# Splitting the per-pair expert weight copies between the Scalar and Vector engines in the MoE loop

A Trainium2 kernel in raw Bass, reviewed for correctness before it was run.

## The reference

~~~python
import numpy as np
import jax
import jax.numpy as jnp
def _softmax(x, axis=-1):
    return jax.nn.softmax(x, axis=axis)
def _gelu(x):
    return jax.nn.gelu(x, approximate=True)
def _silu(x):
    return jax.nn.silu(x)
def _sigmoid(x):
    return jax.nn.sigmoid(x)
def _layernorm(x, axis=-1, eps=1e-05):
    m = jnp.mean(x, axis=axis, keepdims=True)
    v = jnp.var(x, axis=axis, keepdims=True)
    return (x - m) / jnp.sqrt(v + eps)
def _scatter_add(tgt, idx, src, axis=0):
    return tgt.at[idx].add(src)
def _segment_sum(src, seg, n):
    return jax.ops.segment_sum(src, seg, n)
kernel_name = 'mk_macaron_d1_jaxref_r8_19df3a'
def setup_inputs(seed: int=0):
    np.random.seed(seed)
    _w = jnp.asarray
    def _L0_attn_setup():
        import jax, jax.numpy as jnp
        import numpy as np
        EMBED = 256
        HEADS = 16
        HEAD_DIM = EMBED // HEADS
        CHUNK = 128
        BASE = 10000.0
        EPS = 1e-06
        def _alibi_log_decay(h):
            slopes = 2.0 ** (-8.0 * (jnp.arange(h, dtype=jnp.float32) + 1.0) / h)
            return -slopes
        def _lrpe_rotate(x):
            b, n, h, d = x.shape
            half = d // 2
            theta = BASE ** (-2.0 * jnp.arange(half, dtype=jnp.float32) / d)
            ang = jnp.arange(n, dtype=jnp.float32)[:, None] * theta[None, :]
            cos = jnp.cos(ang)[None, :, None, :]
            sin = jnp.sin(ang)[None, :, None, :]
            x1, x2 = (x[..., :half], x[..., half:])
            return jnp.concatenate([x1 * cos - x2 * sin, x1 * sin + x2 * cos], axis=-1)
        def _lightning_attn(q, k, v, log_lam):
            b, n, h, d = q.shape
            C = CHUNK
            nc = n // C
            qc = q.reshape(b, nc, C, h, d).transpose(1, 0, 2, 3, 4)
            kc = k.reshape(b, nc, C, h, d).transpose(1, 0, 2, 3, 4)
            vc = v.reshape(b, nc, C, h, d).transpose(1, 0, 2, 3, 4)
            i = jnp.arange(C, dtype=jnp.float32)
            diff = i[:, None] - i[None, :]
            D = jnp.where(diff[None] >= 0, jnp.exp(log_lam[:, None, None] * diff[None]), 0.0)
            decay_q = jnp.exp(log_lam[None, :] * (i[:, None] + 1.0))
            decay_k = jnp.exp(log_lam[None, :] * (C - 1.0 - i[:, None]))
            lam_C = jnp.exp(log_lam * C)
            def step(S, qkv):
                qi, ki, vi = qkv
                scores = jnp.einsum('bthd,bshd->bhts', qi, ki) * D[None]
                o_intra = jnp.einsum('bhts,bshd->bthd', scores, vi)
                o_inter = jnp.einsum('bthd,bhde->bthe', qi * decay_q[None, :, :, None], S)
                S_new = lam_C[None, :, None, None] * S + jnp.einsum('bshd,bshe->bhde', ki * decay_k[None, :, :, None], vi)
                return (S_new, o_intra + o_inter)
            S0 = jnp.zeros((b, h, d, d), q.dtype)
            _, o = jax.lax.scan(step, S0, (qc, kc, vc))
            return o.transpose(1, 0, 2, 3, 4).reshape(b, n, h, d)
        def _gated_group_rmsnorm(o, gate, weight):
            b, n, d = o.shape
            x = o * jax.nn.sigmoid(gate)
            xg = x.reshape(b, n, HEADS, HEAD_DIM)
            ms = jnp.mean(xg * xg, axis=-1, keepdims=True)
            xg = xg * jax.lax.rsqrt(ms + EPS)
            return xg.reshape(b, n, d) * weight
        key = jax.random.key(seed)
        ks = jax.random.split(key, 8)
        b, n, d = (2, 256, EMBED)
        std = 0.02
        return {'x': jax.random.normal(ks[0], (b, n, d), jnp.float32), 'Wq': jax.random.normal(ks[1], (d, d), jnp.float32) * std, 'Wk': jax.random.normal(ks[2], (d, d), jnp.float32) * std, 'Wv': jax.random.normal(ks[3], (d, d), jnp.float32) * std, 'Wo': jax.random.normal(ks[4], (d, d), jnp.float32) * std, 'Wg1': jax.random.normal(ks[5], (d, HEAD_DIM), jnp.float32) * std, 'Wg2': jax.random.normal(ks[6], (HEAD_DIM, d), jnp.float32) * std, 'norm_weight': jnp.ones((d,), jnp.float32)}
    _L0_attn_in = _L0_attn_setup()
    def _L0_ffn_setup():
        import jax, jax.numpy as jnp
        import numpy as np
        N_GROUP = 8
        TOPK_GROUP = 3
        TOP_K = 6
        ROUTED_SCALE = 1.0
        key = jax.random.key(seed)
        ks = jax.random.split(key, 8)
        B, S, H, I, E = (2, 256, 256, 128, 32)
        SI = 2 * I
        s = 0.02
        return {'hidden_states': jax.random.normal(ks[0], (B, S, H), jnp.float32), 'gate_weight': jax.random.normal(ks[1], (E, H), jnp.float32) * s, 'w1': jax.random.normal(ks[2], (E, I, H), jnp.float32) * s, 'w2': jax.random.normal(ks[3], (E, H, I), jnp.float32) * s, 'w3': jax.random.normal(ks[4], (E, I, H), jnp.float32) * s, 'sw1': jax.random.normal(ks[5], (SI, H), jnp.float32) * s, 'sw2': jax.random.normal(ks[6], (H, SI), jnp.float32) * s, 'sw3': jax.random.normal(ks[7], (SI, H), jnp.float32) * s}
    _L0_ffn_in = _L0_ffn_setup()
    _d = {'L0_attn_x': _L0_attn_in['x'], 'L0_attn_Wq': _L0_attn_in['Wq'], 'L0_attn_Wk': _L0_attn_in['Wk'], 'L0_attn_Wv': _L0_attn_in['Wv'], 'L0_attn_Wo': _L0_attn_in['Wo'], 'L0_attn_Wg1': _L0_attn_in['Wg1'], 'L0_attn_Wg2': _L0_attn_in['Wg2'], 'L0_attn_norm_weight': _L0_attn_in['norm_weight'], 'L0_ffn_gate_weight': _L0_ffn_in['gate_weight'], 'L0_ffn_w1': _L0_ffn_in['w1'], 'L0_ffn_w2': _L0_ffn_in['w2'], 'L0_ffn_w3': _L0_ffn_in['w3'], 'L0_ffn_sw1': _L0_ffn_in['sw1'], 'L0_ffn_sw2': _L0_ffn_in['sw2'], 'L0_ffn_sw3': _L0_ffn_in['sw3']}
    _x0 = _d['L0_attn_x']
    _d['L0_attn_x'] = jax.random.normal(jax.random.fold_in(jax.random.key(seed), 1), (2, 1024, 256), dtype=_x0.dtype)
    del _x0
    return _d
def reference(L0_attn_x, L0_attn_Wq, L0_attn_Wk, L0_attn_Wv, L0_attn_Wo, L0_attn_Wg1, L0_attn_Wg2, L0_attn_norm_weight, L0_ffn_gate_weight, L0_ffn_w1, L0_ffn_w2, L0_ffn_w3, L0_ffn_sw1, L0_ffn_sw2, L0_ffn_sw3):
    def _L0_attn_ref(x, Wq, Wk, Wv, Wo, Wg1, Wg2, norm_weight):
        import jax, jax.numpy as jnp
        import numpy as np
        EMBED = 256
        HEADS = 16
        HEAD_DIM = EMBED // HEADS
        CHUNK = 128
        BASE = 10000.0
        EPS = 1e-06
        def _alibi_log_decay(h):
            slopes = 2.0 ** (-8.0 * (jnp.arange(h, dtype=jnp.float32) + 1.0) / h)
            return -slopes
        def _lrpe_rotate(x):
            b, n, h, d = x.shape
            half = d // 2
            theta = BASE ** (-2.0 * jnp.arange(half, dtype=jnp.float32) / d)
            ang = jnp.arange(n, dtype=jnp.float32)[:, None] * theta[None, :]
            cos = jnp.cos(ang)[None, :, None, :]
            sin = jnp.sin(ang)[None, :, None, :]
            x1, x2 = (x[..., :half], x[..., half:])
            return jnp.concatenate([x1 * cos - x2 * sin, x1 * sin + x2 * cos], axis=-1)
        def _lightning_attn(q, k, v, log_lam):
            b, n, h, d = q.shape
            C = CHUNK
            nc = n // C
            qc = q.reshape(b, nc, C, h, d).transpose(1, 0, 2, 3, 4)
            kc = k.reshape(b, nc, C, h, d).transpose(1, 0, 2, 3, 4)
            vc = v.reshape(b, nc, C, h, d).transpose(1, 0, 2, 3, 4)
            i = jnp.arange(C, dtype=jnp.float32)
            diff = i[:, None] - i[None, :]
            D = jnp.where(diff[None] >= 0, jnp.exp(log_lam[:, None, None] * diff[None]), 0.0)
            decay_q = jnp.exp(log_lam[None, :] * (i[:, None] + 1.0))
            decay_k = jnp.exp(log_lam[None, :] * (C - 1.0 - i[:, None]))
            lam_C = jnp.exp(log_lam * C)
            def step(S, qkv):
                qi, ki, vi = qkv
                scores = jnp.einsum('bthd,bshd->bhts', qi, ki) * D[None]
                o_intra = jnp.einsum('bhts,bshd->bthd', scores, vi)
                o_inter = jnp.einsum('bthd,bhde->bthe', qi * decay_q[None, :, :, None], S)
                S_new = lam_C[None, :, None, None] * S + jnp.einsum('bshd,bshe->bhde', ki * decay_k[None, :, :, None], vi)
                return (S_new, o_intra + o_inter)
            S0 = jnp.zeros((b, h, d, d), q.dtype)
            _, o = jax.lax.scan(step, S0, (qc, kc, vc))
            return o.transpose(1, 0, 2, 3, 4).reshape(b, n, h, d)
        def _gated_group_rmsnorm(o, gate, weight):
            b, n, d = o.shape
            x = o * jax.nn.sigmoid(gate)
            xg = x.reshape(b, n, HEADS, HEAD_DIM)
            ms = jnp.mean(xg * xg, axis=-1, keepdims=True)
            xg = xg * jax.lax.rsqrt(ms + EPS)
            return xg.reshape(b, n, d) * weight
        b, n, d = x.shape
        q = (x @ Wq).reshape(b, n, HEADS, HEAD_DIM)
        k = (x @ Wk).reshape(b, n, HEADS, HEAD_DIM)
        v = (x @ Wv).reshape(b, n, HEADS, HEAD_DIM)
        q = jax.nn.silu(q)
        k = jax.nn.silu(k)
        q = _lrpe_rotate(q)
        k = _lrpe_rotate(k)
        log_lam = _alibi_log_decay(HEADS)
        o = _lightning_attn(q, k, v, log_lam).reshape(b, n, d)
        gate = x @ Wg1 @ Wg2
        o = _gated_group_rmsnorm(o, gate, norm_weight)
        return o @ Wo
    def _L0_ffn_ref(hidden_states, gate_weight, w1, w2, w3, sw1, sw2, sw3):
        import jax, jax.numpy as jnp
        import numpy as np
        N_GROUP = 8
        TOPK_GROUP = 3
        TOP_K = 6
        ROUTED_SCALE = 1.0
        B, S, H = hidden_states.shape
        x = hidden_states.reshape(-1, H)
        T = x.shape[0]
        E = gate_weight.shape[0]
        logits = x.astype(jnp.float32) @ gate_weight.astype(jnp.float32).T
        scores = jax.nn.softmax(logits, axis=-1)
        per_group = E // N_GROUP
        group_scores = scores.reshape(T, N_GROUP, per_group).max(axis=-1)
        _, group_idx = jax.lax.top_k(group_scores, TOPK_GROUP)
        group_mask = jax.nn.one_hot(group_idx, N_GROUP, dtype=scores.dtype).sum(axis=1)
        score_mask = jnp.repeat(group_mask, per_group, axis=1)
        tmp_scores = jnp.where(score_mask > 0, scores, 0.0)
        topk_weight, topk_idx = jax.lax.top_k(tmp_scores, TOP_K)
        topk_weight = topk_weight / (topk_weight.sum(axis=-1, keepdims=True) + 1e-20)
        topk_weight = topk_weight * ROUTED_SCALE
        combine = jnp.zeros((T, E), scores.dtype).at[jnp.arange(T)[:, None], topk_idx].add(topk_weight)
        def body(acc, ws):
            ew1, ew2, ew3, ce = ws
            h = jax.nn.silu(x @ ew1.T) * (x @ ew3.T)
            return (acc + ce[:, None] * (h @ ew2.T), None)
        y, _ = jax.lax.scan(body, jnp.zeros_like(x), (w1, w2, w3, combine.T))
        shared = jax.nn.silu(x @ sw1.T) * (x @ sw3.T) @ sw2.T
        return (y + shared).reshape(B, S, H)
    x = L0_attn_x
    x = x + 0.5 * _L0_ffn_ref(_layernorm(x, axis=-1), L0_ffn_gate_weight, L0_ffn_w1, L0_ffn_w2, L0_ffn_w3, L0_ffn_sw1, L0_ffn_sw2, L0_ffn_sw3)
    x = x + _L0_attn_ref(_layernorm(x, axis=-1), L0_attn_Wq, L0_attn_Wk, L0_attn_Wv, L0_attn_Wo, L0_attn_Wg1, L0_attn_Wg2, L0_attn_norm_weight)
    x = x + 0.5 * _L0_ffn_ref(_layernorm(x, axis=-1), L0_ffn_gate_weight, L0_ffn_w1, L0_ffn_w2, L0_ffn_w3, L0_ffn_sw1, L0_ffn_sw2, L0_ffn_sw3)
    return x
_drawn_inputs = setup_inputs
def setup_inputs(seed=0):
    import zlib
    import numpy as np
    out = dict(_drawn_inputs(seed))
    spreads = {'L0_attn_norm_weight': (1.0, 0.2)}
    factors = {'L0_attn_Wg1': 8.0,
     'L0_attn_Wg2': 8.0,
     'L0_ffn_gate_weight': 8.0,
     'L0_ffn_w1': 8.0,
     'L0_ffn_w2': 8.0,
     'L0_ffn_w3': 8.0,
     'L0_ffn_sw1': 3.466,
     'L0_ffn_sw2': 3.456,
     'L0_ffn_sw3': 3.446}
    for name, (base, spread) in spreads.items():
        noise = np.random.default_rng([zlib.crc32(name.encode()), seed]).standard_normal(out[name].shape)
        drawn = base * np.exp(spread * noise) if base else spread * noise
        out[name] = jnp.asarray(drawn.astype(out[name].dtype))
    for name, factor in factors.items():
        out[name] = (out[name] * factor).astype(out[name].dtype)
    return out
~~~

## The kernel before

This version passed the check below.

Parts that the change does not touch are left out, as marked.

~~~python
import itertools
import numpy as np
import concourse.bass as bass
from concourse import mybir
from contextlib import ExitStack
F32 = mybir.dt.float32
F16 = mybir.dt.float16
I32 = mybir.dt.int32
ALU = mybir.AluOpType
ACT = mybir.ActivationFunctionType
AX = mybir.AxisListType
P = 128
B, N, H = 2, 1024, 256
T = B * N
NT = T // P
KC = H // P
E, I = 32, 128
NG, TOPG, TOPK = 8, 3, 6
EG = E // NG
SI = 256
HEADS, HD = 16, 16
HC = P // HD
CH = N // P
ST = (T * TOPK + E * (P - 1)) // P
ST += ST % 2
NQ = ST // 2
NB = T * TOPK // P
NP = NB // 2
RR = 36
SPAN = (RR + 1) * P
LN_EPS, RMS_EPS = 1e-5, 1e-6
WE = KC * 2 * I
WG = EG * WE
RX = 8
EDGE = 8
EARLY_PAIRS, MAXIMA_AT = 14, 4
AHEAD = 4, 8
NEAR, NEARER = 3, 6
FILLS, FILL = 6, 8
EARLY = 2
GONE, DONE = 6, 7
REST = TOPK - EARLY
ADDS = REST + EARLY - 1
RY = 2
PACED = NQ - NT
RA = 2 * RY
KEEP = 28
RO = 4
PADG, PADE = 2 * NG - TOPG, E + 8 - TOPK
TB, KS = 512, SI // P
QKV = 3 * H
SLOT = 48
SPARE = 32
RB = 2
NOW, LATE = (0, 2), (1, 3)
# ... lines 56 to 63 left out
CONST, CONST_W = constant_layout()
OWN, OWN_W = CONST["odd"][0], CONST_W - CONST["odd"][0]
def begun(value):
    return not isinstance(value, int) or value > 0
def last_of(value, most):
    return min(value, most) if isinstance(value, int) else value
def hold(eng, sem, value, held):
    eng.wait_ge(sem, value)
# ... lines 72 to 86 left out
def program(nc, x_in, w13_in, w2_in, gate_in, sw13_in, sw2_in, wqkv_in, wg1_in, wg2_in, wo_in, nw_in,
            const_in, turn_in, out, table, y_table, columns_table):
    ctx = ExitStack()
    with ctx:
        def sb(name, shape, dt=F32):
            return ctx.enter_context(nc.sbuf_tensor(name, shape, dt))
        def sem(name):
            return ctx.enter_context(nc.semaphore(name))
        bank = [ctx.enter_context(nc.psum_tensor(f"bank{i}", [P, 512], F32)) for i in range(8)]
        x = sb("x", [P, NT * H])
        w13, w2 = sb("w13", [P, E * WE]), sb("w2", [P, E * H])
        const = sb("const", [P, OWN])
        gate = sb("gate", [P, KC * E])
        half, eps_ln = sb("half", [P, 2]), sb("eps_ln", [P, 2])
        held, low = sb("held", [P, NT * H]), sb("low", [P, NG - TOPG])
        def c(name, a=0, b=None):
            o, w = CONST[name]
            return const[:, o + a:o + (w if b is None else b)]
        ident = c("ident")
        s_c, s_big, s_shared = sem("s_c"), sem("s_big"), sem("s_shared")
        s_held, s_half, s_fill = sem("s_held"), sem("s_half"), sem("s_fill")
        s_again = [sem(f"s_again{n}") for n in range(T // TB)]
        s_rows, s_yst = [sem(f"s_rows{u}") for u in range(RX)], [sem(f"s_yst{u}") for u in range(RY)]
        e_xp, e_in, e_wc, e_h, e_s, e_g, e_gp, e_yp, e_y = (
            sem(f"e_{n}") for n in ("xp", "in", "wc", "h", "s", "g", "gp", "yp", "y"))
        ch, chp = Chain(nc.vector, sem("s_ch")), Chain(nc.gpsimd, sem("s_chp"))
        s_x = [sem(f"s_x{q}") for q in range(4)]
        def load_small(sp):
            sp.dma_start(const[:, :], const_in[:, 0:OWN]).then_inc(s_c, 16)
            sp.dma_start(gate[:, :], gate_in).then_inc(s_c, 16)
            xr = x_in.rearrange("(t p) h -> p t h", p=P)
            for q in range(4):
                a, b = q * NT // 4, (q + 1) * NT // 4
                sp.dma_start(x[:, a * H:b * H].rearrange("p (t h) -> p t h", h=H), xr[:, a:b, :]).then_inc(s_x[q], 16)
        def load_experts(sp):
            for g in range(NG):
                sp.dma_start(w13[:, g * WG:(g + 1) * WG], w13_in[:, g * WG:(g + 1) * WG]).then_inc(s_big, 16)
            for g in range(NG // 2):
                sp.dma_start(w2[:, g * WG:(g + 1) * WG], w2_in[:, g * WG:(g + 1) * WG]).then_inc(s_big, 16)
        N_BIG = NG + NG // 2
        spared = [part[:, i * H:(i + 1) * H] for part, n in ((w13, GONE * WE // H), (w2, GONE)) for i in range(n)]
        s_early = [sem(f"s_early{n}") for n in range(EARLY)]
        def inverse_root(chp, out, value, ready):
            n = out.shape[1]
            chp(nc.gpsimd.tensor_tensor(out, value, eps_ln[:, 0:n], ALU.add))
            nc.gpsimd.tensor_tensor(out, out, half[:, 0:n], ALU.pow).then_inc(ready, 1)
# ... lines 133 to 139 left out
        def ffn(f):
            with ExitStack() as mem:
                combine, share = (mem.enter_context(nc.sbuf_tensor(f"{n}_{f}", [P, NT * TOPK], dt))
                                  for n, dt in (("combine", I32), ("share", F32)))
                ring, sw13, sw2 = (mem.enter_context(nc.sbuf_tensor(f"{n}_{f}", [P, width], F32)) for n, width in (
                    ("ring", KC * SPAN), ("sw13", KC * 2 * SI), ("sw2", KS * H)))
                if f == 0:
                    at = list(itertools.accumulate([(NB % RR + 1) * P, HEADS * P * B, 4 * H]))
                    area, staged = (ring[:, a:b] for a, b in itertools.pairwise(at))
                    back = [ring[:, b * REST * H:(b + 1) * REST * H] for b in range(RB)]
                    assert at[-1] <= KC * SPAN
                    back_ok = [ctx.enter_context(nc.semaphore(f"a_back{b}")) for b in range(RB)]
                    def gather_rows(j, b):
                        for k in range(REST):
                            col = (j // B + b * CH) * TOPK + k
                            nc.gpsimd.indirect_dma_start(
                                out=back[j % RB][:, k * H:(k + 1) * H], out_offset=None, in_=y_table,
                                in_offset=bass.IndirectOffsetOnAxis(ap=combine[:, col:col + 1], axis=0)
                            ).then_inc(back_ok[j % RB], 16)
                    all_there, shared = moe(f, combine, share, ring, area, sw13, sw2)
# ... lines 160 to 162 left out
        def moe(f, combine, share, ring, area, sw13, sw2):
            with ExitStack() as mem:
                def sb(name, shape, dt=F32):
                    return mem.enter_context(nc.sbuf_tensor(f"{name}_{f}", shape, dt))
                def sem(name):
                    return ctx.enter_context(nc.semaphore(f"{name}_{f}"))
# ... lines 169 to 173 left out
                own_rows = [held[:, i * H:(i + 1) * H] for i in range(NT)]
                wc = [sb(f"wc{u}", [P, WE]) for u in range(2)]
                mids = sb("mids", [P, 6 * 2 * I])
                es, eg = ([mids[:, (2 * n + u) * 2 * I:(2 * n + u + 1) * 2 * I] for u in range(2)] for n in range(2))
                at = list(itertools.accumulate([0, P, 2 * P, E, E, E, E, E, 6 * NT, P // 2, P // 2]))
                ones, own, start, end, few, count, first_row, st, *others = (
                    mids[:, a:b] for a, b in itertools.pairwise(at))
                before16, ones16 = (a.bitcast(F16) for a in others)
                later_at = list(itertools.accumulate([0, P, E, W6, W6, W6 // 2, W6 // 2]))
                if f == 0:
                    s1, gTs = sb("s1", [P, KS * TB]), [sb(f"gT{u}", [P, KS * TB]) for u in range(2)]
                    y = gTs
                    returned = own_rows + spared
                    wc += [mids[:, 4 * 2 * I:6 * 2 * I], s1[:, KS * TB - WE:KS * TB]]
                    later, top_slot = sb("later", [P, later_at[-1]]), s1[:, 0:NT * 8]
                else:
# ... lines 190 to 207 left out
                    ENDED = len(returned)
# ... lines 209 to 239 left out
                WHOLE = TOPK - 2
# ... lines 241 to 258 left out
                with nc.Block() as block:
                    @block.sync
                    def _(sp):
# ... lines 262 to 275 left out
                        if f == 1:
                            sp.dma_start(columns_table, xnT[:, :]).then_inc(s_st, 16)
                            sp.wait_ge(s_st, 5 * 16)
                            sp.dma_start(w13[:, 0:GONE * WE], w13_in[:, 0:GONE * WE]).then_inc(s_big, 16)
                            sp.dma_start(w2[:, 0:GONE * H], w2_in[:, 0:GONE * H]).then_inc(s_big, 16)
                        if f == 0:
                            sp.wait_ge(s_xt, NT)
# ... lines 283 to 285 left out
                            load_experts(sp)
                            sp.wait_ge(s_big, N_BIG * 16)
                        def store(it, u):
                            m = it * RY + u
                            sp.wait_ge(e_y, done + m * 2 + 2)
                            sp.dma_start(y_table.rearrange("(p t) h -> p t h", t=ST)[:, bass.ds(m * 4, 4), :],
                                         y[u].rearrange("p (t h) -> p t h", h=H)).then_inc(s_yst[u], 16)
                            if f == 1:
                                sp.wait_ge(s_yst[u], (it + NQ // 2 // RY + 1) * 16)
                            elif u > 0:
                                sp.wait_ge(s_yst[u - 1], (it + 1) * 16)
# ... lines 297 to 300 left out
                        if f == 0:
                            with sp.Fori(0, FILLS) as it:
                                sp.dma_start(
                                    y_table.rearrange("(p t) h -> p t h", t=ST)[:, bass.ds(it * FILL + ST - FILLS * FILL, FILL), :],
                                    w13[:, 0:FILL * H].rearrange("p (t h) -> p t h", h=H)).then_inc(s_fill, 16)
                                for u in range(RY):
                                    store(it, u)
                            sp.wait_ge(s_fill, FILLS * 16)
                        with sp.Fori(0 if f else FILLS, turns) as it:
                            for u in range(RY):
                                store(it, u)
                        sp.wait_ge(e_h, done + NQ - EDGE)
                        if f == 0:
                            sp.dma_start(area[:, 0:KC * len(LATE) * TB], columns_table[:, 0:KC * len(LATE) * TB]
# ... lines 315 to 322 left out
                        if f == 0:
                            for u in range(RY):
                                sp.wait_ge(s_yst[u], NQ // 2 // RY * 16)
                            sp.sem_inc(s_there, 4)
                        if f == 1:
# ... lines 328 to 338 left out
                    def _(pool):
# ... lines 340 to 363 left out
                        for q in range(NP):
                            ahead = min(AHEAD[f], NEAR + q // NEARER)
                            if q >= ahead:
                                pool.wait_ge(e_xp, read + q - ahead + 1)
                            for a in range(2):
                                t = 2 * q + a
# ... lines 370 to 373 left out
                        def stored(k, q):
                            at = k * (NT // 4) + q
                            end = pool.value_load(last_of_column[at:at + 1, 0:1], min_val=1, max_val=ST)
                            hold(pool, s_there, end if f else end + 4, s_held)
                        pool.wait_ge(s_known, 2)
                        for n in range(columns):
                            k = TOPK - 1 - n
                            for i in range(NT):
# ... lines 382 to 384 left out
                                if f == 0 and g == 0:
                                    pool.wait_ge(e_xp, NP)
                                if f == 1 and KEEP - NT <= g < KEEP and g % 2 == 0:
                                    pool.wait_ge(e_xp, read + NP - RX + (g - KEEP + NT) // 2 + 1)
                                if g == (KEEP if f else NT):
                                    pool.wait_ge(e_h, done + GONE * NT // 2)
                                    pool.wait_ge(e_yp, done + GONE * NT // 2)
                                if f == 1 and g == KEEP + len(spared):
                                    pool.wait_ge(e_h, done + NQ - EDGE)
                                    pool.wait_ge(e_yp, done + NQ - EDGE)
                                if f == 1 and g == ENDED:
                                    pool.wait_ge(e_yp, done + NQ)
                                if f == 0 and g % 2 == 0 and PACED + g // 2 <= NQ:
                                    pool.wait_ge(e_h, PACED + g // 2)
                                pool.indirect_dma_start(
                                    out=returned[g % len(returned)], out_offset=None, in_=y_table,
                                    in_offset=bass.IndirectOffsetOnAxis(
                                        ap=combine[:, i * TOPK + k:i * TOPK + k + 1], axis=0)
                                ).then_inc(s_back[n] if n < WHOLE else s_last[n - WHOLE][i // 4], 16)
                    @block.scalar
                    def _(act):
# ... lines 406 to 409 left out
                        nc.scalar.mul(first_token[:, :], c("token", 0, 1), float(P))
                        nc.scalar.copy(before16[:, :], c("before"))
                        nc.scalar.copy(v3(iota6, TOPK), wide(c("iota"), TOPK)).then_inc(s_six, 1)
                        for i in range(NT if f == 0 else 0):
                            act.wait_ge(s_tr, i + 1)
                            nc.scalar.copy(xnT[:, :].rearrange("p (c t) -> p c t", c=KC)[:, :, i * P:(i + 1) * P],
                                           bT[i % 2][:, 0:H].rearrange("p (c t) -> p c t", c=KC)).then_inc(s_xt, 1)
                        def silu(it):
# ... lines 418 to 434 left out
                            if f == 0 and i == 2:
                                silu(1)
                        def gate(q, u):
                            act.wait_ge(e_h, done + q + 1)
                            if begun(q - 1):
                                act.wait_ge(e_g, done + q - 1)
                            nc.scalar.activation(two(es[u % 2][:, :]), part(u, 0), ACT.Silu).then_inc(e_s, 1)
                        def output(q, u, lap):
                            act.wait_ge(e_yp, done + q + 1)
                            stored = (f * (NQ // RA) + lap) * 16
                            if u % 2 == 0 and begun(stored):
                                act.wait_ge(s_yst[u // 2], stored)
                            nc.scalar.copy(y[u // 2][:, u % 2 * 2 * H:(u % 2 + 1) * 2 * H], bY[u % 2][:, :]).then_inc(e_y, 1)
                        def experts_of(t, n):
                            _, values = nc.values_load_multi_w_load_instructions(
                                which[0:1, bass.ds(t, n)], engines=[mybir.EngineType.Activation], min_val=0,
                                max_val=E - 1, skip_runtime_bounds_check_because="at most the last expert")
                            return list(values)
                        def weights_in(q, u, expert):
                            if begun(q - 1):
                                act.wait_ge(e_h, done + q - 1)
                            for a in range(2):
                                last = nc.scalar.copy(wc[u % 2 * 2 + a][:, :], w13[:, bass.ds(expert[a] * WE, WE)])
                            last.then_inc(e_wc, 1)
                        def pairs(q0, lap, n=RA, first=False, more=True):
                            expert = experts_of(q0 * 2 + 4, 2 * n if more else 2 * n - 4)
                            for i in range(n):
                                gate(q0 + i, i)
                                if i > 1 or not first:
                                    output(q0 + i - 2, (i - 2) % RA, lap - (i < 2))
                                if i < n - 2 or more:
                                    weights_in(q0 + i + 2, i + 2, expert[2 * i:2 * i + 2])
                        act.wait_ge(s_known, 1)
                        act.wait_ge(s_big, (N_BIG + 2 * f) * 16)
                        expert = experts_of(0, 4)
                        for q in range(2):
                            weights_in(q, q, expert[2 * q:2 * q + 2])
                        pairs(0, 0, first=True)
                        with act.Fori(0, NQ // RA - 2) as it:
                            pairs(it * RA + RA, it + 1)
                        pairs(NQ - RA, NQ // RA - 1, more=False)
                        for u in range(2):
                            output(NQ - 2 + u, RA - 2 + u, NQ // RA - 1)
                        if f == 1:
                            def scaled(n, a=0, b=PAIRS):
# ... lines 480 to 482 left out
                                for p in range(a, b):
# ... lines 484 to 492 left out
                                    last.then_inc(s_scaled, 1)
                            act.wait_ge(e_y, done + NQ)
                            scaled(0)
                            silu(0)
# ... lines 497 to 506 left out
                    def _(dve):
# ... lines 508 to 623 left out
                        dve.wait_ge(s_which, 1)
                        nc.vector.tensor_copy(which[:, :], bPos[:, 0:2 * ST]).then_inc(s_known, 1)
                        def own_slots():
                            dve.wait_ge(s_e, 1)
# ... lines 628 to 630 left out
                        def highest():
# ... lines 632 to 634 left out
                            nc.vector.tensor_reduce(
                                most[:, 0:TOPK * NT // 4].rearrange("p (k q) -> p k q", q=NT // 4),
                                top_slot[:, :].rearrange("p (q t k) -> p k q t", k=8, q=NT // 4)[:, 0:TOPK],
                                AX.X, ALU.max).then_inc(s_own, 1)
# ... lines 639 to 641 left out
                        def last_tiles():
                            dve.wait_ge(e_gp, f + 1)
                            ch(nc.vector.tensor_reduce(red[:, 0:1], bG[0][:, 0:P], AX.X, ALU.max))
                            ch(nc.vector.tensor_scalar(inti[:, 0:1], red[:, 0:1], -1.0, None, ALU.add))
# ... lines 646 to 651 left out
                            nc.vector.scalar_tensor_tensor(x[:, at], bYs[v % len(bYs)][:, :], 0.5, x[:, at], ALU.mult, ALU.add
                                                           ).then_inc(s_yc, 1)
                        if f == 0:
                            for v in range(2 * len(its)):
                                add_shared(v)
                        def copy_in(q, u, at):
                            dve.wait_ge(e_xp, read + q + 1)
                            if begun(q - 1):
                                dve.wait_ge(e_h, done + q - 1)
                            new = bX[u % 2][:, :].rearrange("p (a k i) -> p k a i", a=2, k=KC)
                            last = nc.vector.tensor_copy(
                                blocks[:, :, bass.ds(at, 2 * P)].rearrange("p k (a i) -> p k a i", a=2), new)
                            if isinstance(q, int) and q and q % (RR // 2) == 0:
                                last = nc.vector.tensor_copy(blocks[:, :, RR * P:SPAN], new[:, :, 0])
                            last.then_inc(e_in, 1)
                        def multiply(q, u):
                            dve.wait_ge(e_s, done + q + 1)
                            if begun(q - 1):
                                dve.wait_ge(e_yp, done + q - 1)
                            nc.vector.tensor_tensor(two(eg[u % 2][:, :]), two(es[u % 2][:, :]), part(u, 1), ALU.mult
                                                    ).then_inc(e_g, 1)
                        def chosen_weights():
                            ch(nc.vector.tensor_reduce(red2[:, :], v3(wts[:, :], E), AX.X, ALU.add))
                            ch(nc.vector.tensor_tensor(wts[:, :], wts[:, :], msk16[:, :], ALU.mult))
                        def weight_sums():
                            ch(nc.vector.tensor_reduce(red[:, :], v3(wts[:, :], E), AX.X, ALU.add))
                            ch(nc.vector.scalar_tensor_tensor(red[:, :], red2[:, :], 1e-20, red[:, :], ALU.mult, ALU.add))
                            ch(nc.vector.reciprocal(red[:, :], red[:, :]))
                            ch(nc.vector.tensor_scalar(red[:, :], red[:, :], 0.5, None, ALU.mult))
                        def weights():
                            ch(nc.vector.tensor_tensor(v3(wts[:, :], E), v3(wts[:, :], E), wide(red[:, :], E), ALU.mult))
                        def shares(k):
                            ch(nc.vector.tensor_tensor(v3(equal[:, :], E), v3(place[:, :], E),
                                                       v3(top[:, :], 8)[:, :, k:k + 1].broadcast_to([P, NT, E]), ALU.is_equal))
                            ch(nc.vector.tensor_tensor(equal[:, :], equal[:, :], wts[:, :], ALU.mult))
                            ch(nc.vector.tensor_reduce(v3(share[:, :], TOPK)[:, :, k], v3(equal[:, :], E), AX.X, ALU.add))
                        def add_row(n, i, before, shared):
                            k, g = TOPK - 1 - n, n * NT + i
                            dve.wait_ge(s_back[n], NT * 16)
                            if begun(before):
                                dve.wait_ge(s_add, before)
                            if begun(shared):
                                dve.wait_ge(s_yc, shared)
                            nc.vector.scalar_tensor_tensor(
                                x[:, i * H:(i + 1) * H], returned[g % len(returned)], share[:, i * TOPK + k:i * TOPK + k + 1],
                                x[:, i * H:(i + 1) * H], ALU.mult, ALU.add).then_inc(s_add, 1)
                        def pairs(q0, n, at=None, first=False):
                            for i in range(n):
# ... lines 700 to 702 left out
                                if first and i == 1:
                                    highest()
                                if first and i == 2:
                                    returned_rows()
                                if first and i == MAXIMA_AT:
                                    last_tiles()
                                if first and i == 5:
                                    chosen_weights()
                                if first and i == 6:
                                    weight_sums()
                                if first and i == 7:
                                    weights()
                                if first and 8 <= i < 8 + TOPK:
                                    shares(i - 8)
                                if at is not None:
                                    copy_in(q + 2, i, at + i * 2 * P)
                                elif isinstance(q, int) and q + 2 < NP:
                                    copy_in(q + 2, i, (q + 2) % (RR // 2) * 2 * P)
                                elif not isinstance(q, int) or q + 2 < NQ:
                                    hold(dve, e_in, done + q + 2, e_in)
                                multiply(q, i)
                        for q in range(2):
                            copy_in(q, q, q * 2 * P)
                        pairs(0, EARLY_PAIRS, first=True)
                        at, laps = EARLY_PAIRS, [n * RR // 2 - 2 for n in range(1, NB // RR + 1)] + [NP - 2]
                        for end_of in laps:
                            with dve.Fori(0, (end_of - at) // 2) as it:
                                pairs(it * 2 + at, 2, at=it * 4 * P + (at + 2) % (RR // 2) * 2 * P)
                            pairs(end_of, 2)
                            at = end_of + 2
                        with dve.Fori(0, (NQ - NP) // 2 - 1) as it:
                            pairs(it * 2 + NP, 2)
                        pairs(NQ - 2, 2)
                        if f == 0:
                            for i in range(NT):
                                add_row(0, i, 0, 2 * len(its))
                        else:
                            def add_rows(n, shared, a=0, b=PAIRS):
                                if shared:
                                    dve.wait_ge(s_yc, shared)
                                for p in range(a, b):
                                    dve.wait_ge(s_scaled, n * PAIRS + p + 1)
                                    if n:
                                        dve.wait_ge(s_add, (n - 1) * PAIRS + p + 1)
# ... lines 747 to 772 left out
                    def _(pe):
# ... lines 774 to 858 left out
                        if f == 0:
                            results(2)
                            results(3)
                            pe.wait_ge(s_yc, 2)
                        def experts_of(t, n):
                            _, values = nc.values_load_multi_w_load_instructions(
                                which[0:1, bass.ds(t, n)], engines=[mybir.EngineType.PE], min_val=0, max_val=E - 1,
                                skip_runtime_bounds_check_because="at most the last expert")
                            return list(values)
                        def transpose_in(q, u, lap):
                            pe.wait_ge(s_rows[u], (f * (NP // RX) + lap + 1) * 32)
                            if begun(q - 1):
                                pe.wait_ge(e_in, done + q - 1)
                            for a in range(2):
                                for k in range(KC):
                                    last = nc.tensor.transpose(bX[u % 2][:, a * H + k * P:a * H + (k + 1) * P],
                                                               rows[u][:, a * H + k * P:a * H + (k + 1) * P], ident)
                            last.then_inc(e_xp, 1)
                        def columns_of(t, n):
                            _, values = nc.values_load_multi_w_load_instructions(
                                which[0:1, bass.ds(t + ST, n)], engines=[mybir.EngineType.PE], min_val=0,
                                max_val=RR * P - 1, skip_runtime_bounds_check_because="within the ring")
                            return list(values)
                        def up(q, u, column):
                            pe.wait_ge(e_in, done + q + 1)
                            pe.wait_ge(e_wc, done + q + 1)
                            if begun(q - 1):
                                pe.wait_ge(e_g, done + q - 1)
                            for a in range(2):
                                for m in range(2):
                                    for k in range(KC):
                                        last = nc.tensor.matmul(
                                            bH[u % 2][:, (a * 2 + m) * P:(a * 2 + m + 1) * P],
                                            wc[u % 2 * 2 + a][:, (k * 2 + m) * I:(k * 2 + m + 1) * I],
                                            ring[:, bass.ds(column[a] + k * SPAN, P)],
                                            start=(k == 0), stop=(k == KC - 1))
                            last.then_inc(e_h, 1)
                        def transpose_most():
                            pe.wait_ge(s_own, 2)
                            nc.tensor.transpose(bG[0][:, 0:P], most[:, :], ident).then_inc(e_gp, 1)
                        def down(q, u, expert):
                            pe.wait_ge(e_g, done + q + 1)
                            if begun(q - 1):
                                pe.wait_ge(e_y, done + q - 1)
                            for a in range(2):
                                last = nc.tensor.matmul(bY[u % 2][:, a * H:(a + 1) * H], eg[u % 2][:, a * P:(a + 1) * P],
                                                        w2[:, bass.ds(expert[a] * H, H)], start=True, stop=True)
                            last.then_inc(e_yp, 1)
                        def pairs(q0, lap, n=RX, more=True, first=False):
                            known = {} if first else {i - 4: v for i, v in enumerate(experts_of(q0 * 2 - 4, 4))}
                            for i in range(n):
                                q = q0 + i
                                if more and not (isinstance(q, int) and q + 2 >= NP):
                                    transpose_in(q + 2, (i + 2) % RX, lap + (i + 2) // RX)
                                if i % 4 == 0:
                                    known.update((2 * i + a, v) for a, v in enumerate(experts_of(q * 2, 8)))
                                if i % 2 == 0:
                                    column = columns_of(q * 2, 4)
# ... lines 917 to 919 left out
                                if first and i == 2 and f == 0:
                                    pe.wait_ge(s_yc, 2 * len(its))
                                if i > 1 or not first:
                                    down(q - 2, i, [known[2 * i - 4], known[2 * i - 3]])
                            return known
                        pe.wait_ge(s_known, 1)
                        transpose_in(0, 0, 0)
                        transpose_in(1, 1, 0)
                        pe.wait_ge(s_big, (N_BIG + 2 * f) * 16)
                        pairs(0, 0, first=True)
                        with pe.Fori(0, NP // RX - 2) as it:
                            pairs(it * RX + RX, it + 1)
                        pairs(NP - RX, NP // RX - 1)
                        with pe.Fori(0, (NQ - NP) // 4) as it:
                            pairs(it * 4 + NP, 0, n=4, more=False)
                        known = experts_of(NQ * 2 - 4, 4)
                        down(NQ - 2, NQ - 2, known[0:2])
                        down(NQ - 1, NQ - 1, known[2:4])
                        if f == 0:
                            pe.wait_ge(s_here, 16)
                            pe.wait_ge(e_in, NP)
                            late_products(area, sw13, 0, 0).then_inc(s_h, 1)
                        if f == 1:
                            shared_in(0)
                            pe.wait_ge(e_y, done + NQ)
                            for it in range(1, T // TB):
                                shared_in(it)
# ... lines 947 to 951 left out
        def attention(share, back, back_ok, gather_rows, all_there, shared, area, sw13, sw2, staged, ring):
            with ExitStack() as mem:
                def sb(name, shape, dt=F32):
                    return mem.enter_context(nc.sbuf_tensor(f"{name}_a", shape, dt))
                def pair(name, width, rows=P):
                    return [sb(f"{name}{b}", [rows, width]) for b in range(B)]
                def sem(name):
                    return ctx.enter_context(nc.semaphore(f"a_{name}"))
# ... lines 960 to 1007 left out
                STEPS = range(1, NT + 2)
                STATS_IN = {12: range(0, 6), 13: range(6, 10), 14: range(10, 12)}
                ROOTS_IN = {13: range(0, 3), 14: range(3, 5), 15: range(5, 6), 16: range(6, 8), 17: range(8, 9)}
                NORMS_IN = {14: range(0, 6), 15: range(6, 8)}
                ROOTS_OF = [*((j, j + 2) for j in range(0, NT - 2, 2)), (NT - 2, NT - 1), (NT - 1, NT)]
# ... lines 1013 to 1021 left out
                with nc.Block() as block:
# ... lines 1023 to 1315 left out
                    def _(act):
# ... lines 1317 to 1322 left out
                        def copy_xt(j, b):
                            act.wait_ge(xT_ok, j + 1)
                            if j >= B:
                                act.wait_ge(g_ok, j - B + 1)
                            nc.scalar.copy(xt[b][:, :], bXP[:, 0:H]).then_inc(xt_ok, 1)
                        def silu(j, b):
                            act.wait_ge(qkp_ok, j + 1)
# ... lines 1330 to 1341 left out
                        def gate_weights():
                            act.wait_ge(wg_ok, 1)
                            nc.scalar.copy(wg[:, :], bO[:, :]).then_inc(wg_ok, 1)
                        def copy_qk(j, b):
                            act.wait_ge(tt_ok, j + 1)
# ... lines 1347 to 1350 left out
                            for q in range(2):
                                nc.scalar.activation(kx[q][b][:, :], bTT[:, H:2 * H], ACT.Copy, scale=c_("odd", q, q + 1))
                            nc.scalar.copy(qT[b][:, :], bTT[:, 0:H]).then_inc(kq_ok, 1)
                        def sigmoid_gate(j, b):
                            act.wait_ge(g_ok, j + 1)
# ... lines 1356 to 1637 left out
def constants():
# ... lines 1639 to 1642 left out
    values = {
        "ident": np.eye(P), "before": (p[:, None] < p[None, :]), "iota": np.tile(p, (P, 1)),
# ... lines 1645 to 1671 left out
def kernel(**inputs):
# ... lines 1673 to 1697 left out
    args = [nc.dram_tensor("in_" + k, v.shape, F32, kind="ExternalInput").ap() for k, v in arrays.items()]
    args.append(nc.dram_tensor("out_x", (T, H), F32, kind="ExternalOutput").ap())
    args.append(nc.dram_tensor("token_table", (T, H), F32, kind="Internal").ap())
    args.append(nc.dram_tensor("slot_table", (ST * P, H), F32, kind="Internal").ap())
    args.append(nc.dram_tensor("token_columns", (P, KC * T), F32, kind="Internal").ap())
# ... lines 1703 to 1706 left out
~~~

## The change

Each pair of expert tiles needs two `[P, WE]` blocks of `w13` copied into `wc` before the up-projection, and the Scalar engine made both copies. This version leaves the first tile's copy on the Scalar engine and moves the second to the Vector engine, which now loads the expert numbers from `which` itself. A new semaphore `e_wd` counts the Vector copies, and `up` waits for it beside `e_wc`. The aim is to take work off the Scalar engine in the steady loop.

~~~diff
--- before.py
+++ after.py
@@ -106,10 +106,10 @@
         s_c, s_big, s_shared = sem("s_c"), sem("s_big"), sem("s_shared")
         s_held, s_half, s_fill = sem("s_held"), sem("s_half"), sem("s_fill")
         s_again = [sem(f"s_again{n}") for n in range(T // TB)]
         s_rows, s_yst = [sem(f"s_rows{u}") for u in range(RX)], [sem(f"s_yst{u}") for u in range(RY)]
-        e_xp, e_in, e_wc, e_h, e_s, e_g, e_gp, e_yp, e_y = (
-            sem(f"e_{n}") for n in ("xp", "in", "wc", "h", "s", "g", "gp", "yp", "y"))
+        e_xp, e_in, e_wc, e_wd, e_h, e_s, e_g, e_gp, e_yp, e_y = (
+            sem(f"e_{n}") for n in ("xp", "in", "wc", "wd", "h", "s", "g", "gp", "yp", "y"))
         ch, chp = Chain(nc.vector, sem("s_ch")), Chain(nc.gpsimd, sem("s_chp"))
         s_x = [sem(f"s_x{q}") for q in range(4)]
         def load_small(sp):
             sp.dma_start(const[:, :], const_in[:, 0:OWN]).then_inc(s_c, 16)
@@ -452,11 +452,9 @@
                             return list(values)
                         def weights_in(q, u, expert):
                             if begun(q - 1):
                                 act.wait_ge(e_h, done + q - 1)
-                            for a in range(2):
-                                last = nc.scalar.copy(wc[u % 2 * 2 + a][:, :], w13[:, bass.ds(expert[a] * WE, WE)])
-                            last.then_inc(e_wc, 1)
+                            nc.scalar.copy(wc[u % 2 * 2][:, :], w13[:, bass.ds(expert[0] * WE, WE)]).then_inc(e_wc, 1)
                         def pairs(q0, lap, n=RA, first=False, more=True):
                             expert = experts_of(q0 * 2 + 4, 2 * n if more else 2 * n - 4)
                             for i in range(n):
                                 gate(q0 + i, i)
@@ -669,8 +667,17 @@
                             if begun(q - 1):
                                 dve.wait_ge(e_yp, done + q - 1)
                             nc.vector.tensor_tensor(two(eg[u % 2][:, :]), two(es[u % 2][:, :]), part(u, 1), ALU.mult
                                                     ).then_inc(e_g, 1)
+                        def experts_of(t, n):
+                            _, values = nc.values_load_multi_w_load_instructions(
+                                which[0:1, bass.ds(t, n)], engines=[mybir.EngineType.DVE], min_val=0,
+                                max_val=E - 1, skip_runtime_bounds_check_because="at most the last expert")
+                            return list(values)
+                        def weights_in(q, u, expert):
+                            if begun(q - 1):
+                                dve.wait_ge(e_h, done + q - 1)
+                            nc.vector.tensor_copy(wc[u % 2 * 2 + 1][:, :], w13[:, bass.ds(expert * WE, WE)]).then_inc(e_wd, 1)
                         def chosen_weights():
                             ch(nc.vector.tensor_reduce(red2[:, :], v3(wts[:, :], E), AX.X, ALU.add))
                             ch(nc.vector.tensor_tensor(wts[:, :], wts[:, :], msk16[:, :], ALU.mult))
                         def weight_sums():
@@ -720,9 +727,16 @@
                                     copy_in(q + 2, i, (q + 2) % (RR // 2) * 2 * P)
                                 elif not isinstance(q, int) or q + 2 < NQ:
                                     hold(dve, e_in, done + q + 2, e_in)
                                 multiply(q, i)
+                                if not isinstance(q, int) or q + 2 < NQ:
+                                    if i % 2 == 0:
+                                        expert = experts_of(q * 2 + 4, 4)
+                                    weights_in(q + 2, i, expert[i % 2 * 2 + 1])
+                        dve.wait_ge(s_big, (N_BIG + 2 * f) * 16)
+                        expert = experts_of(0, 4)
                         for q in range(2):
+                            weights_in(q, q, expert[2 * q + 1])
                             copy_in(q, q, q * 2 * P)
                         pairs(0, EARLY_PAIRS, first=True)
                         at, laps = EARLY_PAIRS, [n * RR // 2 - 2 for n in range(1, NB // RR + 1)] + [NP - 2]
                         for end_of in laps:
@@ -881,8 +895,9 @@
                             return list(values)
                         def up(q, u, column):
                             pe.wait_ge(e_in, done + q + 1)
                             pe.wait_ge(e_wc, done + q + 1)
+                            pe.wait_ge(e_wd, done + q + 1)
                             if begun(q - 1):
                                 pe.wait_ge(e_g, done + q - 1)
                             for a in range(2):
                                 for m in range(2):
~~~

## The check

The check is the build for the chip, then a run in the instruction-level simulator with its race detector on. The run must end, and the outputs must be finite and agree with the reference within bounds. The ways it can end:

A. it passes
B. a data race: two accesses to the same memory (SBUF, PSUM or DRAM) that nothing orders, a PSUM bank conflict among them
C. a semaphore race: a wait that different increments can meet, or an increment or clear that is not ordered with a wait and can change what the wait sees
D. deadlock or hang: instructions wait on each other for ever, whether the build finds the cycle, the simulator stops, or the run times out
E. NaN or inf turns up in an output or on the way
F. wrong values: finite, but they differ from the reference by more than the check allows
G. a read of memory that was never written or still holds another tile's data, or an access out of bounds
H. the build refuses the kernel: no space, an operand or instruction that the hardware rules do not allow, or a check of the builder such as low-precision accumulation
I. the chip stops the program with an error

## The review, before the run

**Counts of `e_wd`.** The Vector engine increments once for q = 0 and 1, then once per pair with `q + 2 < NQ`. NQ is 64. The Vector trips cover 0–13, 14–15, 16–17, 18–33, 34–35, 36–45, 46–47, 48–61 and 62–63. Only 62 and 63 skip the copy, so each ffn gives 64 increments. `pe.wait_ge(e_wd, done + q + 1)` asks for at most `done + 64`. There is one producer and one waiter, so no semaphore race.

**Indices.** `experts_of(q * 2 + 4, 4)` at even i covers pairs q+2 and q+3. `expert[i % 2 * 2 + 1]` picks the second tile of each. The last read, at q = 60, ends at column 128 = ST. Every unrolled or looped chunk starts at i = 0, so `expert` is always set first. The destination `wc[u % 2 * 2 + 1]` matches what `up` reads for a = 1.

**Reuse of `wc`.** `weights_in(q + 2)` waits for `e_h >= done + q + 1`, so `up(q)` has finished with that buffer. In f = 0, `wc[3]` is the upper half of `s1`. Its shared-expert use appears to end in Vector program order before `add_shared`. `top_slot` takes columns 0–127 and does not overlap. The f = 1 aliases are not shown; the `s_big` wait covers anything released by SP's `s_st` wait.

**`w13`.** Gathers into the spared part wait for `e_h >= done + 48`. That implies the Vector copies for pairs 0–47, because `up` waits for `e_wd`. 96 tiles at no more than 16 per expert finish experts 0–5. The f = 1 reload is covered by `(N_BIG + 2 * f) * 16`.

**Deadlock.** `up(q)` needs the Vector copy made after `multiply(q - 2)`, which needs only `up(q - 2)` and older work. The new early `s_big` wait depends on SP loads, and nothing visible makes those wait for later Vector work. No cycle found.

**Numerics and resources.** This is an fp32 copy on either engine. One more semaphore and four-value loads look affordable, since PE already loads more values.

**`which`: the least trusted place.** The Vector engine writes it with `nc.vector.tensor_copy(which[:, :], bPos[:, 0:2 * ST]).then_inc(s_known, 1)`. ACT and PE wait for `s_known >= 1` before loading from it. The new Vector path waits only for `s_big`, then runs `expert = experts_of(0, 4)`.

`s_big` counts SP's weight DMAs. In f = 1 those follow `sp.wait_ge(s_st, 5 * 16)`, and nothing visible ties them to the copy into `which`. In f = 0 the `add_shared` calls lie between. They wait on PE results issued before PE's visible `s_known` wait, so they need not supply the order either.

Program order is not enough. The Trainium skill's VectorE page says that the pipeline drain does not make a same-engine read-after-write safe. Its PSUM page says that the sequencer waits for earlier instructions to be dispatched, not completed. A register load is that kind of early reader. The kernel itself puts `ch(...)` around dependent Vector operations, which suggests that the detector demands a semaphore there.

Later loads are covered. `copy_in(0)` waits for `e_xp`, and PE raises it after its own `s_known` wait. Only the first load, placed before `copy_in(0)`, is bare. A `dve.wait_ge(s_known, 1)` using the per-ffn semaphore would close it.

The doubt that remains is whether the detector tracks a register load against its own engine's write, or whether a hidden line supplies the order.

A 27%, B 57%, C 2%, D 4%, E 1%, F 2%, G 3%, H 3%, I 1%.

Forecast: B.

## The result

The version failed with a data race.

~~~text
RaceCondition: Single-core race (core 0)
READ(which_0) without proper synchronization with prior op WRITE(which_0) which is DVE instruction #202, but this READ is only synchronized with DVE instructions through #201.
Prior Instruction I-1444 : DVE TensorCopy wait:S[s_which_0]>=1 out=[dt.int32@which_0_set:[[256, 128], [1, 256]]] in=[dt.float32@bank1_set:[[512, 128], [1, 256]]]  update:S[s_known_0]++1
Current Instruction I-1458 : DVE TensorLoad wait:S[s_big]>=192 out=[R[DVE_tmp_load_which_0_1454], R[DVE_tmp_load_which_0_1455], R[DVE_tmp_load_which_0_1456], R[DVE_tmp_load_which_0_1457]] in=[dt.int32@which_0_set:[[256, 1], [1, 4]]] 
~~~

## The repair

A later version passed the same check. Against the failing version:

~~~diff
--- before.py
+++ after.py
@@ -726,18 +726,19 @@
                                 elif isinstance(q, int) and q + 2 < NP:
                                     copy_in(q + 2, i, (q + 2) % (RR // 2) * 2 * P)
                                 elif not isinstance(q, int) or q + 2 < NQ:
                                     hold(dve, e_in, done + q + 2, e_in)
                                 multiply(q, i)
                                 if not isinstance(q, int) or q + 2 < NQ:
                                     if i % 2 == 0:
                                         expert = experts_of(q * 2 + 4, 4)
                                     weights_in(q + 2, i, expert[i % 2 * 2 + 1])
+                        dve.wait_ge(s_known, 1)
                         dve.wait_ge(s_big, (N_BIG + 2 * f) * 16)
                         expert = experts_of(0, 4)
                         for q in range(2):
                             weights_in(q, q, expert[2 * q + 1])
                             copy_in(q, q, q * 2 * P)
                         pairs(0, EARLY_PAIRS, first=True)
                         at, laps = EARLY_PAIRS, [n * RR // 2 - 2 for n in range(1, NB // RR + 1)] + [NP - 2]
                         for end_of in laps:
                             with dve.Fori(0, (end_of - at) // 2) as it:
~~~

## Why

**The fault.** The change makes the Vector engine read expert numbers from `which` into registers. It places that read behind the wrong semaphore:

`dve.wait_ge(s_big, (N_BIG + 2 * f) * 16)`
`expert = experts_of(0, 4)`

`which` is written by the Vector engine itself, in `nc.vector.tensor_copy(which[:, :], bPos[:, 0:2 * ST]).then_inc(s_known, 1)`. The increment attached to that copy, which marks its completion, is on `s_known`. `s_big` counts SP's loads of `w13` and `w2`. It protects the source of the new weight copy and says nothing about `which`.

**How the message arises.** With f = 0, NG = 8 gives N_BIG = 8 + 4 = 12, so the wait is for 12 × 16 = 192. That is the `wait:S[s_big]>=192` on the reported `TensorLoad`. Its input is one partition and four elements of `which_0`, which is `experts_of(0, 4)`, the load placed before `copy_in(0, 0, 0)`. The prior instruction is the `TensorCopy` out of `bank1`, with `update:S[s_known_0]++1`.

Both are on the Vector engine and the copy comes first in program order. The detector does not take program order as completion. It found the load synchronized only through Vector instruction #201, and the copy is #202.

SP starts the loads behind `s_big` after `sp.wait_ge(s_xt, NT)`, which concerns the transposed tokens. No line shown makes them follow the copy into `which`. In f = 0 the `add_shared` calls stand between copy and load. The PE results shown for them, `results(2)` and `results(3)`, come before PE's `pe.wait_ge(s_known, 1)`, so they need not carry the order back to the Vector engine.

The other two engines shown reading `which` had the right wait. ACT has `act.wait_ge(s_known, 1)` and PE has `pe.wait_ge(s_known, 1)` before their first `experts_of`. The helper was copied to a third engine and that wait was not.

**The repair.** Its one new line is `dve.wait_ge(s_known, 1)`, ahead of the `s_big` wait. The increment is attached to the copy itself, so the load now starts only after the copy has completed. The name `s_known_0` shows that the semaphore is made anew for each `moe` call, so the value 1 is right for both f. The wait cannot block for ever on its own account, because the increment comes from an earlier instruction of the same queue.

This cures the fault: it supplies the missing order and hides no access. The `s_big` wait stays because `w13` still has to have landed. Every other line of the hunk is unchanged context.

Later loads inside `pairs` needed no wait of their own. They follow `copy_in`, which waits for `e_xp`, and in the lines shown PE makes this call's increments of `e_xp` after its own `s_known` wait. In the repaired version the new wait stands before these loads as well, so its passing does not test this.

**Not settled.** The run stopped at f = 0. The same line at f = 1 would wait for `s_big` ≥ 224 and lacks the same order as far as the code shows; that was not run. Which earlier wait synchronized the load through #201 is not shown either.

## On a chip

Harm on a chip is possible but not shown: a stale `which` would give wrong expert numbers for the second tiles of the first two pairs, and thus wrong weights. The Trainium skill's VectorE page measured stale same-engine reads without a semaphore, but also found that one intervening Vector op removes them; it measured datapath operands and not register loads. In f = 0 the `add_shared` operations lie in between, while in f = 1 no such operations are shown there.

## The review in hindsight

The review named the cause and chose the right letter. The deciding step was to ask what each engine waits for before it reads `which`: "ACT and PE wait for `s_known >= 1` before loading from it. The new Vector path waits only for `s_big`". It then refused to take program order on one engine as completion, pointed to `ch(...)` as the kernel's own sign of that rule, and proposed the line that the repair adds. It also rightly singled out the load before `copy_in(0)` as the only bare one.

One small gap: it argued the independence of `s_big` from `which` for f = 1 through `s_st`, and for f = 0 spoke only of `add_shared`. The failure came at f = 0, where `sp.wait_ge(s_xt, NT)` ahead of `load_experts(sp)` was the line to cite.

## What to carry to other kernels

When work moves to another engine, list every buffer that the moved code reads or writes, index tables included, and check that a wait on the new engine orders each access; the waits of the old engine do not come along. A register load from SBUF is a read like any other and needs a wait, direct or through other engines, that follows the completion of the instruction that wrote the bytes, even when that writer is a compute instruction earlier on the same engine, where an explicit drain between them serves too. A wait for a different semaphore in front of the read proves nothing unless its increments are ordered after the write.
